# A change to a kernel

A Trainium2 kernel in raw Bass. Each change is traced through the code before it is run; then its result is given, and at the end why.

## The inputs

From the reference program:

~~~python
kernel_name = 'mk_seq_preln_d1_jaxref_r8_426b5c'
~~~

The reference program's inputs, by name, type and shape:

~~~text
L0_attn_x: float32 [4, 1024, 128]
L0_attn_Wq: float32 [128, 768]
L0_attn_Wk: float32 [128, 768]
L0_attn_Wv: float32 [128, 192]
L0_attn_Wb: float32 [128, 6]
L0_attn_Wa: float32 [128, 6]
L0_attn_A_log: float32 [6]
L0_attn_dt_bias: float32 [6]
L0_attn_conv_q: float32 [768, 4]
L0_attn_conv_k: float32 [768, 4]
L0_attn_conv_v: float32 [192, 4]
L0_attn_Wg: float32 [128, 192]
L0_attn_norm_w: float32 [32]
L0_attn_Wo: float32 [192, 128]
L0_ffn_Wqkv: float32 [6, 128, 3072]
L0_ffn_q_scale: float32 [6, 64]
L0_ffn_k_scale: float32 [6, 64]
L0_ffn_Wo: float32 [6, 1024, 128]
L0_ffn_ln_g: float32 [6, 128]
L0_ffn_ln_b: float32 [6, 128]
L0_ffn_W1: float32 [6, 128, 682]
L0_ffn_b1: float32 [6, 682]
L0_ffn_W2: float32 [6, 341, 128]
L0_ffn_b2: float32 [6, 128]
~~~

## The kernel

This version passes the check below. Parts that the changes do not touch are left out, as marked.

~~~python
from contextlib import ExitStack
import numpy as np
import concourse.bass as bass
from concourse import mybir
ALU = mybir.AluOpType
ACT = mybir.ActivationFunctionType
AX = mybir.AxisListType
F32 = mybir.dt.float32
BF16 = mybir.dt.bfloat16
P = 128
NB = 4
L = 1024
NT = L // P
C = NB * P
EPS = 1e-5
H1, DV, KS = 6, 32, 4
VD = H1 * DV
NQK = 2 * H1
NCH = NQK + 2
GW = VD + 2 * H1
LEVELS = 7
ATANH_TERMS = 9
PRE = 4
DEPTH, HEADS, DH, WIN = 6, 16, 64, 32
INNER = HEADS * DH
NP2 = HEADS // 2
FF = 341
FC = 3
FROWS = [P, P, FF - 2 * P]
KX = WIN + P
NW = P // WIN
QK_SCALE = 8.0
MASKED = -1e30
LN_EXP = "natural_log_exp_and_others"
LN_SHIFT = 20
W_Q, W_K, W_V = 0, INNER, 2 * INNER
W_S = 3 * INNER
W_1 = W_S + 4 * DH
W_O = W_1 + 2 * FF
W_2 = W_O + NP2 * P
W_VEC = W_2 + FC * P
V_G, V_B, V_A, V_GATE, V_B2 = 0, 1, 2, 5, 8
WCOLS = W_VEC + 9
HU, UP = HEADS // 2, NP2 // 2
UNITS = 2 * NT
DV1 = DH + 2
ROTS = 6
NIT = UNITS * UP
FIRST, LAST = -4, NIT + 8
VDMA = 16 * NB * 2 * NW
M_ID, M_LE, M_GT, M_MEAN, M_ONES, M_HEADS, M_OFF = 0, 1, 2, 3, 4, 5, 6
NM = M_OFF + 2 * LEVELS
def linker(eng, sem):
    count = [0]
    def link(ins):
        count[0] += 1
        ins.then_inc(sem, 1)
        eng.wait_ge(sem, count[0])
    return link
def over_batches(ap, n=NB):
    return ap.unsqueeze(1).to_broadcast([ap.shape[0], n, ap.shape[1]])
def along(ap, m):
    return ap.unsqueeze(2).to_broadcast([ap.shape[0], ap.shape[1], m])
def blocks(ap, n=NB):
    return ap.rearrange("p (b n) -> p b n", b=n)
def build(nc, x, w1, conv, wo1, rows1, masks, key_mask, rot, weights, out, x1_dram):
    with ExitStack() as whole:
        def names(*words):
            return [whole.enter_context(nc.semaphore(w)) for w in words]
        def sbuf(ctx, name, shape, dt=F32):
            return ctx.enter_context(nc.sbuf_tensor(name, shape, dt))
        banks = whole.enter_context(nc.psum_tensor("banks", [P, 8, 512], F32))
# ... lines 73 to 79 left out
        def c(i):
            return cst[:, i:i + 1]
# ... lines 82 to 93 left out
        def sb(name, shape, dt=F32):
            return sbuf(ctx, name, shape, dt)
# ... lines 96 to 159 left out
            def _(sp):
                for dst, src in ((w[:], w1), (cw[:], conv), (wo[:], wo1), (msk[:], masks),
                                 (rows[:], rows1.partition_broadcast(P))):
                    sp.dma_start(dst, src).then_inc(load_done, 16)
                sp.wait_ge(load_done, 5 * 16)
# ... lines 165 to 179 left out
            def _(a):
                a.wait_ge(load_done, 5 * 16)
                a.wait_ge(init_done, 1)
                a.activation(neg_a[:], rows[:, 0:H1], ACT.Exp).then_inc(init_done, 1)
                a.wait_ge(init_done, 3)
# ... lines 185 to 188 left out
                def _(sp):
                    sp.dma_start(xin[:], x[:, bass.ds(t * P, P), :].rearrange("b p d -> p b d"))\
                        .then_inc(x_loaded, 16)
                    sp.wait_ge(x_loaded, 16)
                    sp.wait_ge(x1_ready, 1)
                    sp.dma_start(x1_dram[:, :, bass.ds(t * P, P)], blocks(x1[:])).then_inc(x1_stored, 16)
                    sp.wait_ge(x1_stored, 16)
# ... lines 196 to 224 left out
                    def norms(chunks):
                        for n in chunks:
                            pe.wait_ge(sq_ready, n + 1)
                            if n >= 2:
                                pe.wait_ge(ln_done, n - 1)
                            pe.matmul(p[n % 2], ones, sq[:, n % 2, :], start=True, stop=True)\
                                .then_inc(ss_ready, 1)
                    def decay(h):
                        pe.wait_ge(gm_ready, h + 1)
                        if h:
                            pe.wait_ge(pm_ready, h)
                        for b in range(NB):
                            s = slice(b * P, (b + 1) * P)
                            pe.matmul(p[6][:, s], gm[:, h % 2, b, :], le, start=True, stop=True)
                            last = pe.matmul(p[7][:, s], le, gm[:, h % 2, b, :], start=True, stop=True)
                        last.then_inc(decay_ready, 1)
                    def products(h):
                        pe.wait_ge(decay_exp, h + 1)
                        for b in range(NB):
                            s = slice(b * P, (b + 1) * P)
                            k_b, q_b = act_qkv[:, H1 + h, s], act_qkv[:, h, s]
                            pe.matmul(p[6][:, s], k_b, k_b, start=True, stop=True)
                            last = pe.matmul(p[7][:, s], k_b, q_b, start=True, stop=True)
                        last.then_inc(kk_ready, 1)
                    def turn_a(h):
                        pe.wait_ge(a_ready, h + 1)
                        pe.wait_ge(pm_ready, h - h % 2 + 2)
                        for b in range(NB):
                            last = pe.transpose(p[6 + h % 2][:, b * P:(b + 1) * P], am[:, h % 2, b, :], ident)
                        last.then_inc(a_turned, 1)
                    def turn_k(h):
                        pe.wait_ge(at_ready, h + 1)
                        for b in range(NB):
                            last = pe.transpose(p[6 + h % 2][:, b * P:(b + 1) * P],
                                                act_qkv[:, H1 + h, b * P:(b + 1) * P], ident)
                        last.then_inc(ktok_ready, 1)
# ... lines 261 to 358 left out
                    def rstd(n, bank_of_var):
                        a.wait_ge(xc_ready, n)
                        a.activation(sq[:, 0, :], xc[:], ACT.Square).then_inc(lnsq_ready, 1)
                        a.wait_ge(var_ready, n)
                        link(a.activation(lg[:, 0, :], bank_of_var, ACT.Ln, bias=c(C_EPS)))
                        a.activation(rs[:, 0, :], lg[:, 0, :], ACT.Exp, scale=-0.5).then_inc(rstd_ready, 1)
                        a.wait_ge(rstd_ready, n)
# ... lines 366 to 369 left out
                    def take(n):
                        m = P if n < NCH - 1 else VD - P
                        a.wait_ge(proj_ready, n + 1)
                        if n >= PRE:
                            a.wait_ge(conv_ready, n - PRE + 1)
                            a.wait_ge(tail_kept, n - PRE + 1)
                        a.activation(pre[0:m, n % PRE, :, KS - 1:], blocks(p[n % 4][0:m, :]), ACT.Copy)\
                            .then_inc(pre_ready, 1)
                    def last_tap(n):
                        m = P if n < NCH - 1 else VD - P
                        if n >= PRE:
                            a.wait_ge(silu_ready, n - PRE + 1)
                        a.activation(cv[0:m, n % PRE, :], p[n % 4][0:m, :], ACT.Copy,
                                     scale=cw[0:m, n, KS - 1:KS]).then_inc(tap_ready, 1)
                    def silu(n):
                        a.wait_ge(conv_ready, n + 1)
                        a.activation(act_qkv[:, n, :], cv[:, n % PRE, :], ACT.Silu).then_inc(silu_ready, 1)
# ... lines 387 to 403 left out
                    def decays(h):
                        a.wait_ge(decay_ready, h + 1)
                        if h >= 2:
                            a.wait_ge(pm_ready, h - 1)
                        a.activation(gat[:, h % 2, :, :], blocks(p[6]), ACT.Exp)
                        a.activation(gam[:, h % 2, :, :], blocks(p[7]), ACT.Exp).then_inc(decay_exp, 1)
                    def take_at(h):
                        a.wait_ge(a_turned, h + 1)
                        if h >= 2:
                            a.wait_ge(ao_ready, (h // 2) * 2 * (LEVELS - 1))
                        a.activation(at[:, h % 2, :, :], blocks(p[6 + h % 2]), ACT.Copy).then_inc(at_ready, 1)
                    def take_kt(h):
                        a.wait_ge(ktok_ready, h + 1)
                        a.activation(kt[:, h % 2, :, :], blocks(p[6 + h % 2]), ACT.Copy).then_inc(kt_ready, 1)
# ... lines 418 to 500 left out
                    def done(ins, sem, n):
                        ins.then_inc(sem, 1)
                        v.wait_ge(sem, n)
                    def layer_norm(n, src, bank_of_mean, dst):
                        v.wait_ge(mean_ready, n)
                        ins = v.tensor_tensor(xc[:], src, bank_of_mean, ALU.subtract)
                        ins.then_inc(xc_ready, 1)
                        v.wait_ge(xc_ready, n)
                        v.wait_ge(rstd_ready, n)
                        ins = v.tensor_tensor(dst, blocks(xc[:]), blocks(rs[:, 0, :]), ALU.mult)
                        ins.then_inc(xn_ready, 1)
                        v.wait_ge(xn_ready, n)
                    layer_norm(1, xt[:], p[1], blocks(xn[:]))
                    def tap_count(n, tap):
                        return n // 2 * 2 * (KS - 2) + 2 * tap + n % 2 + 1
# ... lines 516 to 559 left out
                    def masked_decay(h):
                        if h >= 2:
                            v.wait_ge(decay_ready, h - 1)
                        for b in range(NB):
                            ins = v.tensor_scalar(gm[:, h % 2, b, :], gt, t24[:, 0, b, h:h + 1], None, ALU.mult)
                        ins.then_inc(gm_ready, 1)
# ... lines 566 to 588 left out
                    def first_t(h):
                        x = h % 2
                        v.wait_ge(a_ready, h + 1)
                        link(v.tensor_tensor(tmp[:, x, :, :], am[:, x, :, :], over_batches(msk[:, M_OFF, :]),
                                             ALU.mult))
                        if h >= 2:
                            v.wait_ge(p1_ready, h // 2 * 2 * (LEVELS - 1) - 1 + x)
                        link(v.tensor_tensor(tr[:, x, :, :], over_batches(ident), tmp[:, x, :, :], ALU.subtract))
                    def first_tt(h):
                        x = h % 2
                        v.wait_ge(at_ready, h + 1)
                        link(v.tensor_tensor(tmp[:, x, :, :], at[:, x, :, :],
                                             over_batches(msk[:, M_OFF + LEVELS, :]), ALU.mult))
                        v.tensor_tensor(tt[:, x, :, :], over_batches(ident), tmp[:, x, :, :], ALU.subtract)\
                            .then_inc(t_ready, 1)
# ... lines 604 to 663 left out
                    done(v.tensor_reduce(om[:, 0, :], osq[:].rearrange(flat, h=H1), AX.X, ALU.add), om_ready, 1)
                    link(v.tensor_tensor(sg[:].rearrange(flat, h=H1), sg[:].rearrange(flat, h=H1),
                                         over_batches(rows[:, 2 * H1:2 * H1 + DV], NB * H1), ALU.mult))
                    v.wait_ge(ostd_ready, 1)
                    link(v.tensor_tensor(o[:].rearrange(flat, h=H1), o[:].rearrange(flat, h=H1),
                                         along(om[:, 2, :], DV), ALU.mult))
                    done(v.tensor_tensor(o[:], o[:], sg[:], ALU.mult), on_ready, 1)
                    v.wait_ge(wo_ready, 1)
                    done(v.tensor_tensor(x1[:], p[2], xt[:], ALU.add), x1_ready, 1)
                    layer_norm(2, x1[:], p[3], y[:, :, bass.ds(t * P + 1, P)])
            nc.all_engine_barrier(sems_to_clear=range(first, x1_stored.num + 1))
def ffn_products(g):
    if g < 8:
        return ()
    return {2: ("mean",), 3: ("var",), 4: tuple(("gate", i) for i in range(FC)),
            5: tuple(("lin", i) for i in range(FC)), 6: ("down",)}.get(g % 8, ())
def turns(g):
    U = (g + 4) // 4
    if U >= UNITS:
        return (None,) * 4
    return ((None,) * 4, (None, None, None, ("k", U, 0)), (("k", U, 1), ("k", U, 2), None, ("k", U, 3)),
            tuple(("q", U, b) for b in range(NB)))[g % 4]
def local_layers(nc, sbuf, names, p, banks, y, msk, ident, c, cols, key_mask, rot, weights):
    C_EPS, C_ZERO, C_NORM, C_NSC = cols
    mean_m = msk[:, M_MEAN, :]
    out_bank, turn_bank = p[3], p[2]
    sc = banks[:, 4:6, 0:NB * 2 * WIN]
    sc_in = sc.rearrange("p h (b n) -> p h b n", b=NB)
    pv = banks[:, 6:8, 0:NB * DV1].rearrange("p h (b n) -> p h b n", b=NB)
    with ExitStack() as ctx:
        def sb(name, shape, dt=F32):
            return sbuf(ctx, name, shape, dt)
        w = sb("w2s", [P, WCOLS])
        base = sb("base", [P, NT, 4, DH])
        tabs = sb("tabs", [P, NT, 4, DH])
        kmask = sb("kmask", [P, NT, 2 * WIN], BF16)
        idb = sb("idb", [P, P], BF16)
        kx = sb("kx", [P, NP2, NB, KX])
        qt = sb("qt", [P, NP2, C])
        v_tok = sb("v_tok", [P, NB, HU, DV1])
        v2 = sb("v2", [P, 2, NB, NW, UP * DV1])
        xs = sb("xs", [P, 2, C])
        sq = sb("sq2", [P, 2, C])
        prod = sb("prod", [P, 2, 2, HU, DH])
        turn = sb("turn", [P, ROTS, HU, DH])
        ss = sb("ss", [P, 2, NB, HU])
        lns = sb("lns", [P, NB, HU])
        rs = sb("rs2", [P, 2, NB, HU])
        e = sb("e", [P, 2, NB, 2, 2 * WIN])
        pt = sb("pt", [P, 2, C])
        att = sb("att", [P, 2, NB, 2, DH])
        ot = sb("ot2", [P, 3, C])
        mx = sb("mx", [P, 2, NB])
        rc = sb("rc", [P, 2, NB])
        y1 = sb("y1", [P, NB, 1 + P])
        xf = sb("xf", [P, C])
        xc = sb("xc2", [P, C])
        hid = msk[:, M_OFF:M_OFF + FC * NB, :].rearrange("p (i b) n -> p i (b n)", b=NB)
        w_init, w_loaded, next_loaded, init_ready = names("w_init", "w_loaded", "next_loaded", "init_ready")
        (tab_ready, xs_ready, a_done, a_free0, a_free1, sq_done, red_done, ln_done, stat_done,
         add_done, rot_done, t_done, t_taken, kept, vd0, vd1, v_moved, scores_ready, max_done,
         sub_done, exp_done, pv_done, rc_done, att_done, o_done, res_done, xf_ready, sq1_ready,
         lnv_done, rstd_ready, xn_ready, carry_done, xm_done) = names(
            "tab2_ready", "xs2_ready", "a_done", "a_free0", "a_free1", "sq2_done", "red_done", "ln2_done",
            "stat_done", "add_done", "rot_done", "t_done", "t_taken", "kept", "vd0", "vd1", "v_moved",
            "scores_ready", "max_done", "sub_done", "exp_done", "pv_done", "rc_done", "att_done",
            "o2_done", "res_done", "xf_ready", "sq1_ready", "lnv_done", "rstd2_ready", "xn2_ready",
            "carry_done", "xm_done")
        a_free, vd = (a_free0, a_free1), (vd0, vd1)
        def vec(i, n=P):
            return w[0:n, W_VEC + i:W_VEC + i + 1]
        a_use, t_use = {}, {}
        for g in range(FIRST, LAST):
            for n in range(2):
                if g + 4 < NIT:
                    a_use["x", g, n] = len(a_use)
            for name in ffn_products(g):
                a_use["c", g // 8 - 1, name] = len(a_use)
            if g + 4 < NIT:
                a_use["x", g, 2] = len(a_use)
            order = turns(g)
            if 0 <= g - 1 < NIT:
                t_use["att", g - 1] = len(t_use)
            if order[0]:
                t_use[order[0]] = len(t_use)
            if 0 <= g < NIT:
                t_use["p", g] = len(t_use)
            for r in order[1:]:
                if r:
                    t_use[r] = len(t_use)
        def item_use(U, i):
            return a_use["x", 4 * U - 4 + i // 3, i % 3]
        def a_bank(n):
            return p[n % 2]
        with nc.Block() as block:
            @block.sync
            def _(sp):
                sp.dma_start(sq[:, 0, :], key_mask).then_inc(w_init, 16)
                sp.dma_start(base[:], rot).then_inc(w_loaded, 16)
                sp.dma_start(w[:, 0:W_1], weights[0, :, 0:W_1]).then_inc(w_loaded, 16)
                sp.wait_ge(w_loaded, 32)
            @block.vector
            def _(v):
                for ap in (y[:, :, 0:1], kx[:], v2[:], y1[:], qt[:]):
                    v.memset(ap, 0.0)
                v.memset(v_tok[:], 1.0)
                v.tensor_copy(idb[:], ident).then_inc(init_ready, 1)
                v.wait_ge(w_init, 16)
                v.tensor_copy(kmask[:].rearrange("p t n -> p (t n)"), sq[:, 0, :]).then_inc(init_ready, 1)
                v.wait_ge(init_ready, 2)
        nc.all_engine_barrier(sems_to_clear=range(w_init.num, init_ready.num + 1))
        def layer_program(layer):
            with nc.Block(no_gpsimd_drain=True) as block:
                @block.sync
                def _(sp):
                    sp.dma_start(w[:, W_1:], weights[bass.ds(layer, 1), :, W_1:].rearrange("l p n -> p (l n)"))\
                        .then_inc(w_loaded, 16)
                    for U in range(UNITS):
                        h, t = U % 2, U // 2
                        if t:
                            sp.wait_ge(pv_done, 4 * (U - 1))
                            for x in range(2):
                                sp.dma_start(v2[x * 64:x * 64 + WIN, h, :, 0, :],
                                             v2[x * 64 + WIN:(x + 1) * 64, h, :, NW - 1, :]).then_inc(v_moved, 16)
                            sp.wait_ge(v_moved, 32 * (U - 1))
                        for b in range(NB):
                            n = item_use(U, 8 + b)
                            sp.wait_ge(a_free[n % 2], n // 2 + 1)
                            for x in range(2):
                                src = v_tok[:, b, x * UP:(x + 1) * UP, :].rearrange("p h d -> p (h d)")
                                sp.dma_start(v2[x * 64 + WIN:(x + 1) * 64, h, b, 0, :], src[0:WIN, :])\
                                    .then_inc(vd[h], 16)
                                for i in range(1, NW):
                                    sp.dma_start(v2[x * 64:(x + 1) * 64, h, b, i, :],
                                                 src[(i - 1) * WIN:(i + 1) * WIN, :]).then_inc(vd[h], 16)
                    sp.wait_ge(vd0, VDMA * NT)
                    sp.wait_ge(vd1, VDMA * NT)
                    sp.wait_ge(tab_ready, 1)
                    sp.wait_ge(a_done, item_use(UNITS - 1, 11) + 1)
                    sp.dma_start(w[:, 0:W_1], weights[bass.ds(layer + 1, 1), :, 0:W_1]
                                 .rearrange("l p n -> p (l n)")).then_inc(next_loaded, 16)
                    sp.wait_ge(next_loaded, 16)
                    sp.wait_ge(w_loaded, 16)
                @block.tensor
                def _(pe):
                    def bank_free(n):
                        if n >= 2:
                            pe.wait_ge(a_free[n % 2], n // 2)
                    def turn_free(n):
                        if n:
                            pe.wait_ge(t_taken, n)
                    def project(g, n):
                        i = (g % 4) * 3 + n
                        U = (g + 4) // 4
                        t, h, kind, b = U // 2, U % 2, i // 4, i % 4
                        use = a_use["x", g, n]
                        if i == 0:
                            pe.wait_ge(xs_ready, 2 * t + 2)
                        bank_free(use)
                        at = (W_K, W_Q, W_V)[kind] + h * 512
                        pe.matmul(a_bank(use), xs[:, t % 2, b * P:(b + 1) * P], w[:, at:at + 512],
                                  start=True, stop=True).then_inc(a_done, 1)
                    def scores(g):
                        U, j, t = g // 4, (g // 4 % 2) * 4 + g % 4, g // 8
                        pe.wait_ge(t_taken, t_use["q", U, 3] + 1)
                        if g:
                            pe.wait_ge(sub_done, g)
                        for h in range(2):
                            pe.matmul(blocks(sc[:, h, :]), idb[:],
                                      kmask[:, t:t + 1, :].to_broadcast([P, NB, 2 * WIN]),
                                      start=True, stop=False, skip_group_check=True)
                        for b in range(NB):
                            for n in range(NW):
                                for h in range(2):
                                    r = slice(h * DH, (h + 1) * DH)
                                    last = pe.matmul(
                                        sc[n * WIN:(n + 1) * WIN, h, b * 2 * WIN:(b + 1) * 2 * WIN],
                                        qt[r, j, b * P + n * WIN:b * P + (n + 1) * WIN],
                                        kx[r, j, b, n * WIN:(n + 2) * WIN],
                                        start=False, stop=True, skip_group_check=True)
                        last.then_inc(scores_ready, 1)
                    def turn_heads(r):
                        kind, U, b = r
                        seq = U * 8 + (4 if kind == "q" else 0) + b
                        pe.wait_ge(rot_done, seq + 1)
                        turn_free(t_use[r])
                        src = turn[:, seq % ROTS, :, :].rearrange("p h d -> p (h d)")
                        for i in range(UP):
                            last = pe.transpose(turn_bank[:, i * P:(i + 1) * P], src[:, i * P:(i + 1) * P], ident)
                        last.then_inc(t_done, 1)
                    def turn_probs(g):
                        pe.wait_ge(exp_done, g + 1)
                        turn_free(t_use["p", g])
                        for b in range(NB):
                            last = pe.transpose(turn_bank[:, b * P:(b + 1) * P],
                                                e[:, g % 2, b, :, :].rearrange("p h n -> p (h n)"), ident)
                        last.then_inc(t_done, 1)
                    def values(g):
                        U, i = g // 4, g % 4
                        h2, t = U % 2, U // 2
                        pe.wait_ge(t_taken, t_use["p", g] + 1)
                        if i == 0:
                            pe.wait_ge(vd[h2], VDMA * (t + 1))
                            if t:
                                pe.wait_ge(v_moved, 32 * (U - 1))
                        if g:
                            pe.wait_ge(att_done, g)
                        for b in range(NB):
                            for n in range(NW):
                                for h in range(2):
                                    r = slice(h * DH, (h + 1) * DH)
                                    last = pe.matmul(
                                        pv[n * WIN:(n + 1) * WIN, h, b, :],
                                        pt[r, g % 2, b * P + n * WIN:b * P + (n + 1) * WIN],
                                        v2[r, h2, b, n, i * DV1:(i + 1) * DV1],
                                        start=True, stop=True, skip_group_check=True)
                        last.then_inc(pv_done, 1)
                    def turn_att(g):
                        pe.wait_ge(att_done, g + 1)
                        turn_free(t_use["att", g])
                        for b in range(NB):
                            last = pe.transpose(turn_bank[:, b * P:(b + 1) * P],
                                                att[:, g % 2, b, :, :].rearrange("p h n -> p (h n)"), ident)
                        last.then_inc(t_done, 1)
                    def output(g):
                        j = g % NP2
                        pe.wait_ge(t_taken, t_use["att", g] + 1)
                        if g == 0:
                            pe.wait_ge(w_loaded, 16)
                        if j == 0 and g:
                            pe.wait_ge(res_done, g // 8)
                        pe.matmul(out_bank, w[:, W_O + j * P:W_O + (j + 1) * P], ot[:, g % 3, :],
                                  start=(j == 0), stop=(j == NP2 - 1)).then_inc(o_done, 1)
                    def ffn(t, name):
                        n = a_use["c", t, name]
                        bank_free(n)
                        if name == "mean":
                            pe.wait_ge(xf_ready, 2 * t + 2)
                            pe.matmul(a_bank(n), mean_m, xf[:], start=True, stop=True).then_inc(a_done, 1)
                        elif name == "var":
                            pe.wait_ge(sq1_ready, t + 1)
                            pe.matmul(a_bank(n), mean_m, hid[:, 0, :], start=True, stop=True).then_inc(a_done, 1)
                        elif name == "down":
                            for i in range(FC):
                                m = a_use["c", t, ("lin", i)]
                                pe.wait_ge(a_free[m % 2], m // 2 + 1)
                                r = FROWS[i]
                                last = pe.matmul(a_bank(n), w[0:r, W_2 + i * P:W_2 + (i + 1) * P], hid[0:r, i, :],
                                                 start=(i == 0), stop=(i == FC - 1))
                            last.then_inc(a_done, 1)
                        else:
                            which, i = name
                            pe.wait_ge(xn_ready, t + 1)
                            r = FROWS[i]
                            at = W_1 + i * P + (FF if which == "gate" else 0)
                            pe.matmul(a_bank(n)[0:r, :], w[:, at:at + r], xf[:], start=True, stop=True)\
                                .then_inc(a_done, 1)
                    for g in range(FIRST, LAST):
                        feed, attend, behind = g + 4 < NIT, 0 <= g < NIT, 0 <= g - 1 < NIT
                        order = turns(g)
                        if feed:
                            project(g, 0)
                        if attend:
                            scores(g)
                        if behind:
                            turn_att(g - 1)
                        if feed:
                            project(g, 1)
                        if order[0]:
                            turn_heads(order[0])
                        for name in ffn_products(g):
                            ffn(g // 8 - 1, name)
                        if attend:
                            turn_probs(g)
                        if feed:
                            project(g, 2)
                        if order[1]:
                            turn_heads(order[1])
                        if behind:
                            output(g - 1)
                        if order[2]:
                            turn_heads(order[2])
                        if attend:
                            values(g)
                        if order[3]:
                            turn_heads(order[3])
                @block.scalar
                def _(a):
                    def square(g, n):
                        i = (g % 4) * 3 + n
                        U = (g + 4) // 4
                        use = a_use["x", g, n]
                        a.wait_ge(a_done, use + 1)
                        if i < 8:
                            r = U * 8 + i
                            if r >= 2:
                                a.wait_ge(red_done, r - 1)
                            a.activation(sq[:, r % 2, :], a_bank(use), ACT.Square).then_inc(sq_done, 1)
                        else:
                            if U:
                                a.wait_ge(vd[(U - 1) % 2], VDMA * ((U - 1) // 2 + 1))
                            a.activation(v_tok[:, i - 8, :, 0:DH],
                                         a_bank(use).rearrange("p (h d) -> p h d", h=HU), ACT.Copy)\
                                .then_inc(a_free[use % 2], 1)
                    def inverse_norms(q):
                        a.wait_ge(red_done, 4 * q + 4)
                        a.activation(lns[:], ss[:, q % 2, :, :], ACT.Ln, scale=2.0 ** LN_SHIFT,
                                     bias=c(C_NORM)).then_inc(ln_done, 1)
                        a.wait_ge(ln_done, q + 1)
                        if q >= 2:
                            a.wait_ge(rot_done, 4 * q - 4)
                        a.activation(rs[:, q % 2, :, :], lns[:], ACT.Exp, scale=-0.5, bias=c(C_NSC))\
                            .then_inc(stat_done, 1)
                    def take_heads(r):
                        kind, U, b = r
                        h = U % 2
                        a.wait_ge(t_done, t_use[r] + 1)
                        if U >= 2:
                            a.wait_ge(scores_ready, 4 * (U - 1))
                        src = turn_bank.rearrange("p (i n) -> p i n", i=UP)
                        if kind == "k":
                            if U >= 2:
                                a.wait_ge(kept, U - 1)
                            a.activation(kx[:, h * UP:(h + 1) * UP, b, WIN:KX], src, ACT.Copy).then_inc(t_taken, 1)
                        else:
                            a.activation(qt[:, h * UP:(h + 1) * UP, b * P:(b + 1) * P], src, ACT.Copy)\
                                .then_inc(t_taken, 1)
                    def take_probs(g):
                        a.wait_ge(t_done, t_use["p", g] + 1)
                        if g >= 2:
                            a.wait_ge(pv_done, g - 1)
                        a.activation(pt[:, g % 2, :], turn_bank, ACT.Copy).then_inc(t_taken, 1)
                    def take_att(g):
                        a.wait_ge(t_done, t_use["att", g] + 1)
                        if g >= 3:
                            a.wait_ge(o_done, g - 2)
                        a.activation(ot[:, g % 3, :], turn_bank, ACT.Copy).then_inc(t_taken, 1)
                    def exponents(g):
                        a.wait_ge(sub_done, g + 1)
                        a.activation(e[:, g % 2, :, :, :], e[:, g % 2, :, :, :], ACT.Exp, scale=QK_SCALE)\
                            .then_inc(exp_done, 1)
                    def ffn(t, k):
                        if k == 2:
                            n = a_use["c", t, "mean"]
                            a.wait_ge(a_free[n % 2], n // 2 + 1)
                            if t:
                                n = a_use["c", t - 1, "down"]
                                a.wait_ge(a_done, n + 1)
                            a.activation(hid[:, 0, :], xc[:], ACT.Square).then_inc(sq1_ready, 1)
                        elif k == 3:
                            n = a_use["c", t, "var"]
                            a.wait_ge(a_done, n + 1)
                            a.activation(hid[:, 1, :], a_bank(n), ACT.Ln, bias=c(C_EPS))\
                                .then_inc(a_free[n % 2], 1)
                            a.wait_ge(a_free[n % 2], n // 2 + 1)
                            a.activation(hid[:, 2, :], hid[:, 1, :], ACT.Exp, scale=-0.5).then_inc(rstd_ready, 1)
                        elif k == 4:
                            if t == 0:
                                a.wait_ge(w_loaded, 16)
                            a.wait_ge(xn_ready, t + 1)
                            for i in range(FC):
                                n = a_use["c", t, ("gate", i)]
                                a.wait_ge(a_done, n + 1)
                                a.activation(hid[0:FROWS[i], i, :], a_bank(n)[0:FROWS[i], :], ACT.Gelu,
                                             bias=vec(V_GATE + i, FROWS[i])).then_inc(a_free[n % 2], 1)
                            a.preload_act_table_set(LN_EXP)
                    a.preload_act_table_set(LN_EXP)
                    for g in range(FIRST, LAST):
                        feed, attend, behind = g + 4 < NIT, 0 <= g < NIT, 0 <= g - 1 < NIT
                        order, group = turns(g), 2 * ((g + 4) // 4)
                        if feed:
                            square(g, 0)
                        if behind:
                            take_att(g - 1)
                        if feed:
                            square(g, 1)
                        if attend:
                            exponents(g)
                        if order[0]:
                            take_heads(order[0])
                        if feed and g % 4 == 1:
                            inverse_norms(group)
                        if 8 <= g:
                            ffn(g // 8 - 1, g % 8)
                        if attend:
                            take_probs(g)
                        if feed:
                            square(g, 2)
                        if order[1]:
                            take_heads(order[1])
                        if order[2]:
                            take_heads(order[2])
                        if feed and g % 4 == 2:
                            inverse_norms(group + 1)
                        if order[3]:
                            take_heads(order[3])
                @block.gpsimd
                def _(gp):
                    def swapped_sum(U, i):
                        r = U * 8 + i
                        use = item_use(U, i)
                        gp.wait_ge(a_free[use % 2], use // 2 + 1)
                        if r >= ROTS:
                            m = r - ROTS
                            gp.wait_ge(t_done, t_use["kq"[m // 4 % 2], m // 8, m % 4] + 1)
                        halves = "p h (s d) -> p h s d"
                        gp.tensor_tensor(turn[:, r % ROTS, :, :].rearrange(halves, s=2),
                                         prod[:, r % 2, 0, :, :].rearrange(halves, s=2),
                                         prod[:, r % 2, 1, :, :].rearrange(halves, s=2)[:, :, ::-1, :],
                                         ALU.add).then_inc(add_done, 1)
                    def normalise(U, i):
                        r, q, b = U * 8 + i, U * 2 + i // 4, i % 4
                        gp.wait_ge(stat_done, q + 1)
                        gp.wait_ge(add_done, r + 1)
                        gp.tensor_tensor(turn[:, r % ROTS, :, :], turn[:, r % ROTS, :, :],
                                         along(rs[:, q % 2, b, :], DH), ALU.mult).then_inc(rot_done, 1)
                    for U in range(UNITS):
                        for i in range(0, 4):
                            swapped_sum(U, i)
                        for i in range(0, 4):
                            normalise(U, i)
                        for i in range(4, 8):
                            swapped_sum(U, i)
                        for i in range(4, 8):
                            normalise(U, i)
                @block.vector
                def _(v):
                    def rotate(g, n):
                        i = (g % 4) * 3 + n
                        U = (g + 4) // 4
                        use = a_use["x", g, n]
                        if i >= 8:
                            return
                        r, t, kind = U * 8 + i, U // 2, i // 4
                        v.wait_ge(sq_done, r + 1)
                        if r >= 2:
                            v.wait_ge(add_done, r - 1)
                        which = slice(2, 4) if kind == 0 else slice(0, 2)
                        v.tensor_tensor(prod[:, r % 2, :, :, :],
                                        a_bank(use).rearrange("p (h d) -> p h d", h=HU).unsqueeze(1)
                                        .to_broadcast([P, 2, HU, DH]),
                                        tabs[:, t, which, :].unsqueeze(2).to_broadcast([P, 2, HU, DH]),
                                        ALU.mult).then_inc(a_free[use % 2], 1)
                    def sums(g, n):
                        i = (g % 4) * 3 + n
                        U = (g + 4) // 4
                        if i >= 8:
                            return
                        r, q, b = U * 8 + i, U * 2 + i // 4, i % 4
                        if q >= 2:
                            v.wait_ge(stat_done, q - 1)
                        v.tensor_reduce(ss[:, q % 2, b, :], sq[:, r % 2, :].rearrange("p (h d) -> p h d", h=HU),
                                        AX.X, ALU.add).then_inc(red_done, 1)
                    def keep_keys(U):
                        h = U % 2
                        v.wait_ge(scores_ready, 4 * (U - 1))
                        v.tensor_copy(kx[:, h * UP:(h + 1) * UP, :, 0:WIN],
                                      kx[:, h * UP:(h + 1) * UP, :, P:KX]).then_inc(kept, 1)
                    def shifted_in(t):
                        half, at = P // 2, t * P
                        if t >= 2:
                            v.wait_ge(a_done, item_use(2 * t - 3, 11) + 1)
                        v.tensor_copy(blocks(xs[0:half, t % 2, :]), y[0:half, :, at + 1:at + 1 + P])\
                            .then_inc(xs_ready, 1)
                        v.tensor_copy(blocks(xs[half:P, t % 2, :]), y[half:P, :, at:at + P]).then_inc(xs_ready, 1)
                    def shifted_scores(g):
                        v.wait_ge(scores_ready, g + 1)
                        v.tensor_reduce(mx[:], sc_in, AX.X, ALU.max).then_inc(max_done, 1)
                        v.wait_ge(max_done, g + 1)
                        if g >= 2:
                            v.wait_ge(t_done, t_use["p", g - 2] + 1)
                        v.tensor_tensor(e[:, g % 2, :, :, :].rearrange("p b h n -> p h b n"), sc_in,
                                        mx[:].unsqueeze(3).to_broadcast([P, 2, NB, 2 * WIN]), ALU.subtract)\
                            .then_inc(sub_done, 1)
                    def normalise(g):
                        v.wait_ge(pv_done, g + 1)
                        v.reciprocal(rc[:].unsqueeze(3), pv[:, :, :, DH:DH + 1]).then_inc(rc_done, 1)
                        v.wait_ge(rc_done, g + 1)
                        if g >= 2:
                            v.wait_ge(t_done, t_use["att", g - 2] + 1)
                        v.tensor_tensor(att[:, g % 2, :, :, :].rearrange("p b h n -> p h b n"), pv[:, :, :, 0:DH],
                                        rc[:].unsqueeze(3).to_broadcast([P, 2, NB, DH]), ALU.mult)\
                            .then_inc(att_done, 1)
                    def ffn(t, k):
                        if k == 1:
                            v.wait_ge(o_done, 8 * t + 8)
                            if t:
                                v.tensor_copy(y1[:, :, 0:1], y1[:, :, P:P + 1]).then_inc(carry_done, 1)
                            else:
                                v.memset(y1[:, :, 0:1], 0.0).then_inc(carry_done, 1)
                            v.wait_ge(carry_done, t + 1)
                            v.tensor_tensor(y1[:, :, 1:1 + P], blocks(out_bank), y[:, :, t * P + 1:t * P + 1 + P],
                                            ALU.add).then_inc(res_done, 1)
                            v.wait_ge(res_done, t + 1)
                            half = P // 2
                            v.tensor_copy(blocks(xf[0:half, :]), y1[0:half, :, 1:1 + P]).then_inc(xf_ready, 1)
                            v.tensor_copy(blocks(xf[half:P, :]), y1[half:P, :, 0:P]).then_inc(xf_ready, 1)
                        elif k == 2:
                            n = a_use["c", t, "mean"]
                            v.wait_ge(a_done, n + 1)
                            v.wait_ge(xf_ready, 2 * t + 2)
                            v.tensor_tensor(xc[:], xf[:], a_bank(n), ALU.subtract).then_inc(a_free[n % 2], 1)
                        elif k == 3:
                            v.wait_ge(rstd_ready, t + 1)
                            v.tensor_tensor(xc[:], xc[:], hid[:, 2, :], ALU.mult).then_inc(xm_done, 1)
                            v.wait_ge(xm_done, t + 1)
                            if t == 0:
                                v.wait_ge(w_loaded, 16)
                            v.tensor_scalar(xf[:], xc[:], vec(V_G), vec(V_B), ALU.mult, ALU.add)\
                                .then_inc(xn_ready, 1)
                        elif k == 5:
                            for i in range(FC):
                                n, r = a_use["c", t, ("lin", i)], FROWS[i]
                                m = a_use["c", t, ("gate", i)]
                                v.wait_ge(a_done, n + 1)
                                v.wait_ge(a_free[m % 2], m // 2 + 1)
                                v.scalar_tensor_tensor(hid[0:r, i, :], a_bank(n)[0:r, :], vec(V_A + i, r),
                                                       hid[0:r, i, :], ALU.add, ALU.mult)\
                                    .then_inc(a_free[n % 2], 1)
                        elif k == 6:
                            n = a_use["c", t, "down"]
                            v.wait_ge(a_done, n + 1)
                            v.scalar_tensor_tensor(y[:, :, t * P + 1:t * P + 1 + P], blocks(a_bank(n)), vec(V_B2),
                                                   y1[:, :, 1:1 + P], ALU.add, ALU.add).then_inc(a_free[n % 2], 1)
                    v.tensor_tensor(tabs[:].rearrange("p t i d -> p t (i d)"),
                                    base[:].rearrange("p t i d -> p t (i d)"),
                                    over_batches(w[:, W_S:W_S + 4 * DH], NT), ALU.mult).then_inc(tab_ready, 1)
                    shifted_in(0)
                    v.wait_ge(tab_ready, 1)
                    for g in range(FIRST, LAST):
                        feed, attend = g + 4 < NIT, 0 <= g < NIT
                        U = (g + 4) // 4
                        if feed:
                            rotate(g, 0)
                        if attend:
                            shifted_scores(g)
                        if feed:
                            if g % 4 == 0 and U >= 2:
                                keep_keys(U)
                            sums(g, 0)
                            rotate(g, 1)
                        if 8 <= g:
                            ffn(g // 8 - 1, g % 8)
                        if feed:
                            sums(g, 1)
                            rotate(g, 2)
                        if attend:
                            normalise(g)
                        if feed:
                            sums(g, 2)
                        if g % 8 == 3 and g < NIT - 8:
                            shifted_in(g // 8 + 1)
            nc.all_engine_barrier(sems_to_clear=range(w_loaded.num, xm_done.num + 1))
        with nc.Fori(0, DEPTH) as layer:
            layer_program(layer)
def final_sum(nc, sbuf, names, p, y, ident, x1_dram, out):
    with ExitStack() as ctx:
        x1 = sbuf(ctx, "x1f", [P, NB, P])
        s = sbuf(ctx, "sf", [P, NB, P])
        o = sbuf(ctx, "of", [P, NB, P])
        x1_loaded, sum_ready, sum_turned, out_ready, out_stored = names(
            "x1_loaded", "sum_ready", "sum_turned", "out_ready", "out_stored")
        with nc.Fori(0, NT) as t:
            with nc.Block(no_gpsimd_drain=True) as block:
                @block.sync
                def _(sp):
                    sp.dma_start(x1[:], x1_dram[:, :, bass.ds(t * P, P)]).then_inc(x1_loaded, 16)
                    sp.wait_ge(out_ready, 1)
                    sp.dma_start(out[:, bass.ds(t * P, P), :].rearrange("b p d -> p b d"), o[:])\
                        .then_inc(out_stored, 16)
                    sp.wait_ge(out_stored, 16)
                @block.vector
                def _(v):
                    v.wait_ge(x1_loaded, 16)
                    v.tensor_tensor(s[:], x1[:], y[:, :, bass.ds(t * P + 1, P)], ALU.add).then_inc(sum_ready, 1)
                    v.wait_ge(sum_ready, 1)
                @block.tensor
                def _(pe):
                    pe.wait_ge(sum_ready, 1)
                    for b in range(NB):
                        last = pe.transpose(p[0][:, b * P:(b + 1) * P], s[:, b, :], ident)
                    last.then_inc(sum_turned, 1)
                    pe.wait_ge(sum_turned, 1)
                @block.scalar
                def _(a):
                    a.wait_ge(sum_turned, 1)
                    a.activation(o[:], blocks(p[0]), ACT.Copy).then_inc(out_ready, 1)
                    a.wait_ge(out_ready, 1)
            nc.all_engine_barrier(sems_to_clear=range(x1_loaded.num, out_stored.num + 1))
def shape_constants():
    i, j = np.arange(P)[:, None], np.arange(P)[None, :]
    m = np.zeros((P, NM, P), np.float32)
    m[:, M_ID], m[:, M_LE], m[:, M_GT] = i == j, i <= j, i > j
    m[:, M_MEAN], m[:, M_ONES], m[:, M_HEADS] = 1.0 / P, 1.0, i // DH == j // DH
    for n in range(LEVELS):
        s = 1 << n
        low = (i // (2 * s) == j // (2 * s)) & (i // s % 2 == 1) & (j // s % 2 == 0)
        m[:, M_OFF + n], m[:, M_OFF + LEVELS + n] = low, low.T
    key = np.zeros((P, NT, 2 * WIN), np.float32)
    r, k = (np.arange(P) % WIN)[:, None], np.arange(2 * WIN)[None, :]
    hidden = np.where(k < WIN, k < r, k - WIN > r)
    key[:] = np.where(hidden, MASKED, 0.0)[:, None, :]
    key[0:WIN, 0, 0:WIN] = MASKED
    half = np.arange(0, DH, 2, dtype=np.float32)
    inv_freq = (1.0 / 10000.0 ** (half / np.float32(DH))).astype(np.float32)
    pos = np.arange(L, dtype=np.float32)
    f = (pos[:, None] * inv_freq[None, :]).astype(np.float32).astype(np.float64)
    base = ((half + np.float32(0.4 * DH)) / np.float32(1.4 * DH)).astype(np.float64)
    scale = base[None, :] ** ((pos - L // 2) / (WIN // 2))[:, None].astype(np.float64)
    full = np.tile(scale, (1, 2))
    cos, sin = np.tile(np.cos(f), (1, 2)), np.tile(np.sin(f), (1, 2))
    sin[:, DH // 2:] *= -1.0
    tab = np.stack([cos * full, sin * full, cos / full, sin / full], axis=1)
    tab = tab.reshape(NT, P, 4, DH).transpose(1, 0, 2, 3).astype(np.float32)
    return m, key.reshape(P, NT * 2 * WIN), np.ascontiguousarray(tab)
def laid_out(d):
    g = {k: np.asarray(v) for k, v in d.items()}
    a = {k[8:]: v for k, v in g.items() if k.startswith("L0_attn_")}
    f = {k[7:]: v for k, v in g.items() if k.startswith("L0_ffn_")}
    def rows(m, n):
        full = np.zeros((n * P, m.shape[1]), np.float32)
        full[:m.shape[0]] = m
        return full.reshape(n, P, -1).transpose(1, 0, 2).reshape(P, -1)
    w1 = np.concatenate([a["Wq"], a["Wk"], a["Wv"], a["Wg"], a["Wb"], a["Wa"]], axis=1)
    conv = rows(np.concatenate([a["conv_q"], a["conv_k"], a["conv_v"]]), NCH).reshape(P, NCH, KS)
    wo1 = rows(a["Wo"], 2).reshape(P, 2, P)
    rows1 = np.concatenate([a["A_log"], a["dt_bias"], a["norm_w"]])
    v_cols = (np.arange(INNER).reshape(2, UP, 2, DH).transpose(0, 2, 1, 3)).reshape(-1)
    per_layer = []
    for i in range(DEPTH):
# ... lines 1294 to 1300 left out
        per_layer.append(np.concatenate([wq, wk, wv[:, v_cols], np.tile(scales, (P, 1)), f["W1"][i],
# ... lines 1302 to 1306 left out
def program(nc, arrays):
    ap = {n: nc.dram_tensor(f"in_{n}", v.shape, mybir.dt.from_np(v.dtype), kind="ExternalInput").ap()
          for n, v in arrays.items()}
    out = nc.dram_tensor("out", (NB, L, P), F32, kind="ExternalOutput").ap()
    x1_dram = nc.dram_tensor("x1_dram", (P, NB, L), F32, kind="Internal").ap()
    build(nc, ap["x"], ap["w1"], ap["conv"], ap["wo1"], ap["rows1"], ap["masks"],
          ap["key_mask"], ap["rot"], ap["weights"], out, x1_dram)
def kernel(**inputs):
    import concourse.bacc as bacc
    from concourse.bass_utils import run_bass_kernel_spmd as run
    nc = bacc.Bacc("TRN2", target_bir_lowering=False, num_devices=1)
    arrays = {n: np.ascontiguousarray(v) for n, v in laid_out(inputs).items()}
    program(nc, arrays)
    r = run(nc, [{f"in_{n}": v for n, v in arrays.items()}], core_ids=[0])
    return r.results[0]["out"]
~~~

## The check

Each version is built for the chip and then run in the instruction-level simulator with its race detector on. The run must end, and the outputs must be finite and agree with the reference within bounds. A version can fail by a data race, a semaphore race, a deadlock, NaN or inf, wrong values, a read of memory that it has not written, or a refusal by the build. The simulator fills memory that was never written with NaN and refuses most reads of bytes that still belong to an earlier tile.

## Change 1, to the kernel above

~~~diff
--- before.py
+++ after.py
@@ -742,10 +742,10 @@
             if g + 4 < NIT:
                 a_use["x", g, 2] = len(a_use)
             order = turns(g)
+            if order[0]:
+                t_use[order[0]] = len(t_use)
             if 0 <= g - 1 < NIT:
                 t_use["att", g - 1] = len(t_use)
-            if order[0]:
-                t_use[order[0]] = len(t_use)
             if 0 <= g < NIT:
                 t_use["p", g] = len(t_use)
             for r in order[1:]:
@@ -926,13 +926,15 @@
                         if attend:
                             scores(g)
                         if behind:
-                            turn_att(g - 1)
+                            values(g - 1)
                         if feed:
                             project(g, 1)
                         if order[0]:
                             turn_heads(order[0])
                         for name in ffn_products(g):
                             ffn(g // 8 - 1, name)
+                        if behind:
+                            turn_att(g - 1)
                         if attend:
                             turn_probs(g)
                         if feed:
@@ -943,8 +945,6 @@
                             output(g - 1)
                         if order[2]:
                             turn_heads(order[2])
-                        if attend:
-                            values(g)
                         if order[3]:
                             turn_heads(order[3])
                 @block.scalar
@@ -1033,8 +1033,6 @@
                         order, group = turns(g), 2 * ((g + 4) // 4)
                         if feed:
                             square(g, 0)
-                        if behind:
-                            take_att(g - 1)
                         if feed:
                             square(g, 1)
                         if attend:
@@ -1043,6 +1041,8 @@
                             take_heads(order[0])
                         if feed and g % 4 == 1:
                             inverse_norms(group)
+                        if behind:
+                            take_att(g - 1)
                         if 8 <= g:
                             ffn(g // 8 - 1, g % 8)
                         if attend:
@@ -1201,15 +1201,15 @@
                             if g % 4 == 0 and U >= 2:
                                 keep_keys(U)
                             sums(g, 0)
+                        if 0 <= g - 1 < NIT:
+                            normalise(g - 1)
+                        if feed:
                             rotate(g, 1)
                         if 8 <= g:
                             ffn(g // 8 - 1, g % 8)
                         if feed:
                             sums(g, 1)
                             rotate(g, 2)
-                        if attend:
-                            normalise(g)
-                        if feed:
                             sums(g, 2)
                         if g % 8 == 3 and g < NIT - 8:
                             shifted_in(g // 8 + 1)
~~~

### Trace

1. Hunks in the diff's order.
 - `t_use` table: the number of `order[0]` now comes before `("att", g-1)`; this numbers `turn_bank` p[2], `t_done` and `t_taken`.
 - PE: `values(g - 1)` takes the place of `turn_att(g - 1)` after `scores(g)`; it touches pt, v2, pv in p[6:8], `pv_done`.
 - PE: `turn_att(g - 1)` goes behind `order[0]` and behind the `ffn` products.
 - PE: `values(g)` at the end of the trip is removed.
 - ACT: `take_att(g - 1)` moves from behind `square(g, 0)` to behind `inverse_norms`, still ahead of `ffn`; it touches ot and `t_taken`.
 - DVE: `normalise(g)` is removed and `normalise(g - 1)` placed before `rotate(g, 1)`; it touches pv, rc, att, `att_done`.

2. Does the numbering match both queues? The table gives order[0], att, p, order[1:]. PE issues turn_heads(order[0]), turn_att, turn_probs, order[1..3]. ACT issues the takes in that same order. At g=1: k of U=1, att 0, p 1. All three agree.

3. Is pt safe with `values` one trip late? `take_probs(g)` waits `pv_done >= g-1`, which is values(g-2), the last reader of slot g%2. At g=2 it waits for 1, values(0), issued in trip 1. For the last trip, values(NIT-1) runs at g=NIT because `behind` holds there. Closed by that wait.

4. Is v2 overwritten early? SP waits `pv_done >= 4*(U - 1)`. At U=2 that is 4, meaning values(0..3), exactly the readers of half 0. values(3) now sits in trip 4. ACT needs the V copies of U=2 only at its i=8 item of U=3, g=10. The order holds and no cycle forms.

5. Can pv or att collide? values(g-1) waits `att_done >= g-1`, so normalise(g-2) has read p[6:8]. normalise(g-1) waits `pv_done >= g`. att slot (g-1)%2 is guarded by `t_done` of att g-3. At g=3 the slot is 0 and the guard is att 0. These are completion counts, so they order the engines as well as the banks.

6. Do scores and normalise form a ring? scores(g) waits `sub_done >= g`, from trip g-1. DVE performs shifted_scores(g) and then waits for values(g-1), which follows scores(g) on PE and needs only the older att_done and p takes. No ring.

7. Now the products placed between. PE in trip g runs `ffn(...)` and then `turn_att(g - 1)`. ACT runs `take_att(g - 1)` and then `ffn(g // 8 - 1, g % 8)`. Does any PE product need a release from ACT's same-trip `ffn`?
 - g=10, mean: its bank was last used by x0, freed by rotate(10,0); xf_ready came at g=9. Fine.
 - g=11, var: `sq1_ready` comes from ACT at g=10, and x0 there is freed by `square(11, 0)`. Fine.
 - g=12, three gates, examined next.

8. Numbers for g=12. Trips -4..9 give 14*3 = 42 uses; g=10 and g=11 give 4 each, total 50. So x0=50, x1=51, gate0=52, gate1=53, gate2=54. gate2 calls `bank_free(54)`: `pe.wait_ge(a_free[n % 2], n // 2)`, a_free0 >= 27. Bank 0 uses 0,2,...,50 give 26 releases. The 27th is use 52, gate0, released only by ACT's Gelu `.then_inc(a_free[n % 2], 1)` in k == 4.

9. Can ACT reach that Gelu? Before it stands take_att(11), waiting `t_done >= t_use["att", 11] + 1`. Turns before it: 32 head turns (U=0..3), 12 probs, 11 atts, so att 11 has number 55 and the wait is 56. Trip 12 has `order[0]` None. The 56th increment comes from turn_att(11), which PE issues after all of ffn. PE waits for semaphores in program order, and the Trainium skill's PSUM page has only LDWEIGHTS pulled ahead while matmuls start and complete in program order. PE waits for a_free0=27 and ACT waits for t_done=56: a closed ring.

10. Could another engine supply either count? a_free0's later DVE releases belong to uses that PE has not issued; t_done is incremented only by PE turns. DVE does free x1 (51) through rotate(12,1), so gate1 proceeds, but gate2 does not. Previously turn_att stood before the products and take_att before ACT's `ffn`, so both queues agreed.

11. Remaining: `output(g - 1)` waits t_taken of att and lies after turn_att; DVE k == 1 waits for output(g-2), from the preceding trip. Both hold. build and laid_out are partly left out but untouched.

12. Weighing: steps 3 to 6 show the accesses ordered up to g=12. The ring of steps 8 and 9 is certain on every schedule, in the first layer, before any output. The forecast is a stop with PE and ACT waiting on each other.

Verdict before the run: it deadlocks (chance of passing: 3 in 100).

### Result

The version deadlocked.

~~~text
DeadlockException: Deadlock detected!
simulate(): machine quiescent with 5 timeline(s) still parked — deadlock:
  Core 0: ACT waits for PE, PE waits for ACT.
  The program has branches, so an instruction said to be still to come may never run.
  Core 0: ACT is stuck at I-10184 (EventSemaphore, just before kernel.py:1000): t_done (Sem182) is 55 and must be >= 56. PE I-3004 (Matmult, kernel.py:852) adds 1 on each pass of its loop, and PE is stuck in that loop at I-4336; 255 more instructions would add to it.
  Core 0: PE is stuck at I-4336 (EventSemaphore, just before kernel.py:919): a_free0 (Sem174) is 26 and must be >= 27. ACT I-9848 (Activation, kernel.py:965) adds 1 on each pass of its loop, and ACT is stuck in that loop at I-10184; 131 more instructions would add to it.
  Core 0: PL is stuck at I-11791 (EventSemaphore, just before kernel.py:1070): a_free1 (Sem175) is 26 and must be >= 28. ACT I-9858 (Activation, kernel.py:965) adds 1 on each pass of its loop, and ACT is stuck in that loop at I-10184; 131 more instructions would add to it.
  Core 0: SP is stuck at I-2499 (DMACopy, kernel.py:794): a_free1 (Sem175) is 26 and must be >= 33. ACT I-9858 (Activation, kernel.py:965) adds 1 on each pass of its loop, and ACT is stuck in that loop at I-10184; 131 more instructions would add to it.
  Core 0: DVE is stuck at I-12674 (EventSemaphore, just before kernel.py:1102): sq2_done (Sem176) is 34 and must be >= 35. ACT I-9818 (Activation, kernel.py:961) adds 1 on each pass of its loop, and ACT is stuck in that loop at I-10184; 127 more instructions would add to it.
~~~

## Trying a fix

Steps 8 and 9 found this ring: ACT holds `take_att(11)` at `t_done` 55 of 56, while PE holds gate2 at `a_free0` 26 of 27. ACT must run its `ffn` before `take_att`, matching PE's new order; moving PE's `turn_att` forward would undo the change's aim.

~~~diff
--- before.py
+++ after.py
@@ -1042,8 +1042,8 @@
                         if feed and g % 4 == 1:
                             inverse_norms(group)
+                        if 8 <= g:
+                            ffn(g // 8 - 1, g % 8)
                         if behind:
                             take_att(g - 1)
-                        if 8 <= g:
-                            ffn(g // 8 - 1, g % 8)
                         if attend:
                             take_probs(g)
~~~

ACT now runs the Gelu of gate0 before it waits for `turn_att(11)`, so gate2 gets its bank. The takes keep the order `order[0]`, att, p. The new risk is a wait inside ACT's `ffn` that needs the postponed take: mean needs DVE's `normalise(g - 1)`, fed by `values(g - 1)`, and var and gates need only earlier PE work. None needs the current att take. Slot reuse of ot and pt stays guarded, so a pass is likely. Chance of passing: 91 in 100.

The patched version passed the check.

The run confirms that ACT's `ffn` ahead of `take_att(g - 1)` cures the ring; the patched version was not run on a chip. It gives up taking att before that `ffn`. "var and gates need only earlier PE work" is false: gate1 needs `rotate(12, 1)` on DVE, behind `normalise(11)`. ACT's side is not the only place to mend: moving `turn_att` ahead of the products would undo that one move alone, and the late `values` and `normalise` would stay.

## Why change 1 failed

The rule comes from the code and the message: two in-order queues must not each place the increment that the other needs behind their own wait. In the original kernel, `turn_att(g - 1)` stood before the products and `take_att(g - 1)` before ACT's `ffn`. A chip would hang too (not run), and the Trainium skill's hang-debugging page lists unsatisfiable semaphore waits as a cause.

The trace in hindsight. Steps 8 and 9 decided it, and their counts hold. Step 10 also holds: a_free1 stands at 26, the releases of the odd uses 1 to 51, which is what gate1 needs.

Step 2 is false in its example, "At g=1: k of U=1, att 0, p 1". At g=1 `order[0]` is None; the order is att 0, p 1, then ("k", 1, 0) as `order[3]`. The three orders still agree.

Step 6 is false in "needs only the older att_done and p takes": for the first item of a unit, `values` also waits for `vd[h2]` and, when t is not 0, for `v_moved`. SP supplies both from V copies and `values` of earlier trips, so its answer of no ring between scores and normalise still holds.

The patched version supports the closures of steps 3 to 6 in the simulator, since it keeps the delayed `values` and `normalise`.

To carry over. When an instruction with a wait or an increment is moved on one of two in-order queues, compare the sequence on both queues, bank releases included, and look for the first trip in which one queue waits for an increment that the other gives only behind a wait on the first.
